# A change to a kernel

A Trainium2 kernel in raw Bass. Each change is traced through the code before it is run; then its result is given, and at the end why.

## The inputs

From the reference program:

~~~python
kernel_name = 'mk_recurrent_d1_jaxref_r8_f52d35'
~~~

The reference program's inputs, by name, type and shape:

~~~text
L0_attn_hidden_states: float32 [2, 1024, 512]
L0_attn_in_proj_w: float32 [512, 2048]
L0_attn_conv_w: float32 [1024, 4]
L0_attn_conv_b: float32 [1024]
L0_attn_x_proj_w: float32 [64, 1024]
L0_attn_dt_proj_w: float32 [1024, 32]
L0_attn_dt_bias: float32 [1024]
L0_attn_A_log: float32 [1024, 16]
L0_attn_D_param: float32 [1024]
L0_attn_out_proj_w: float32 [512, 1024]
L0_attn_dt_ln_w: float32 [32]
L0_attn_B_ln_w: float32 [16]
L0_attn_C_ln_w: float32 [16]
L0_ffn_gate_q: int32 [1376, 512]
L0_ffn_gate_scale: float32 [1376]
L0_ffn_gate_A: float32 [512, 32]
L0_ffn_gate_B: float32 [32, 1376]
L0_ffn_up_q: int32 [1376, 512]
L0_ffn_up_scale: float32 [1376]
L0_ffn_up_A: float32 [512, 32]
L0_ffn_up_B: float32 [32, 1376]
L0_ffn_down_q: int32 [512, 1376]
L0_ffn_down_scale: float32 [512]
L0_ffn_down_A: float32 [1376, 32]
L0_ffn_down_B: float32 [32, 512]
~~~

## The kernel

This version passes the check below. Parts that the changes do not touch are left out, as marked.

~~~python
from contextlib import ExitStack
import numpy as np
import concourse.bass as bass
from concourse import mybir
F32 = mybir.dt.float32
I32 = mybir.dt.int32
ALU = mybir.AluOpType
ACT = mybir.ActivationFunctionType
AX = mybir.AxisListType
P = 128
NB, L, H = 2, 1024, 512
D, NS, R, KC = 1024, 16, 32, 4
E = R + 2 * NS
I = 1376
IT = 11
IM = 126
HK, DB, TB = H // P, D // P, L // P
HALVES, DH = 2, DB // 2
CH = L // HALVES
JD = CH // P
LN_EPS, RMS_EPS = 1e-5, 1e-6
Q_ZERO, Q_STEP, LR_SCALE = 7.5, 0.005, 0.02
CW, CB, DTB, DP, AL = 0, KC, KC + 1, KC + 2, KC + 3
NCC = AL + NS
W_HALF = IT + DH
W_USES = DB + HALVES * W_HALF
FILL = 3
LATE = IT - FILL
STEPS = [("z", i, s) for i in range(DH) for s in range(2 * HK)] + [("d", j, s) for j in range(CH // P)
                                                                  for s in range(IT)]
QUARTERS = 4 * (NS - LATE)
REST = 6
def steps_of(p, h):
    steps = STEPS if h else STEPS[:-REST]
    return steps[len(steps) * p // QUARTERS:len(steps) * (p + 1) // QUARTERS]
def ends(p, h):
    done = []
    for kind, i, s in steps_of(p, h):
        if kind == "z" and s % HK == HK - 1:
            done.append(("z", i, s // HK))
        if kind == "d" and s == IT - 1:
            done.append(("d", i, 0))
    return done
SP_LATE = [("B", 9), ("Z", 0), ("B", 10), ("Z", 1), ("B", 11), ("z", 0, 0), ("Z", 2), ("z", 0, 1),
# ... lines 45 to 47 left out
T_ACT = TB + 2
T_DVE = HALVES * NS * TB
YA = 6
YG = 3
YD = TB - YA
Y_ORDER = [2, 0, 3, 4, 5, 1, 6, 7]
def y_order(n):
    return list(range(TB)) if n == NS - 1 else Y_ORDER
def y_pos(n, tb):
    return y_order(n).index(tb)
TD_HALF = (NS - 1) * YD + TB
TC_HALF = (NS - 1) * YA
SCRATCH = 2048
LR_USES = 3 * IT
QD = 3
def prepared(m):
    return range(IT * m // (DB - 1), IT * (m + 1) // (DB - 1)) if m + 1 < DB else range(0)
A_USES = DB
M_HALF = 2 * IT + 2 * DH + JD
TH_TURNS = [DH // 2 + JD // 2, DH // 2 + JD // 2 - 1, DH // 2, DH // 2, 1]
M_USES = HALVES * M_HALF + TB
def build(nc, x, w_in, chan, w_x, w_dt, ln_w, w_out, gu_q, gu_s, dn_q, dn_s, lr_a, lr_b, out):
    ctx = ExitStack()
    with ctx:
        def sb(name, shape, dt=F32):
            return ctx.enter_context(nc.sbuf_tensor(name, shape, dt))
        def sem(name):
            return ctx.enter_context(nc.semaphore(name))
        w_gu = nc.dram_tensor("w_gu_scratch", [IT, P, 2 * HK * IM], F32).ap()
        ss_rows = nc.dram_tensor("ss_rows_scratch", [NB, E, L], F32).ap()
        z_rows = nc.dram_tensor("z_scratch", [NB, DB, P, L], F32).ap()
        g_rows = nc.dram_tensor("g_scratch", [NB, L, H], F32).ap()
# ... lines 80 to 83 left out
        yT = sb("yT", [P, TB, DH * P])
# ... lines 85 to 89 left out
        w_dn = sb("w_dn", [P, IT, H])
# ... lines 91 to 93 left out
        cc = sb("cc", [P, DB, NCC])
        lnw = sb("lnw", [P, E])
        st = sb("st", [P, TB, 6])
        mv = sb("mv", [P, TB, 2])
        rs = sb("rs", [P, TB])
# ... lines 99 to 114 left out
        dt_flat = dt[:, :, :].rearrange("p a c -> p (a c)")
        dtx_flat = dtx[:, :, :].rearrange("p a c -> p (a c)")
        WT = 2 * HK * IM
        wf = hid_flat[:, 0:QD * WT].rearrange("p (t c) -> p t c", t=QD)
        qs = [a[:, t, 0:WT].bitcast(I32) for a in (ub, bn) for t in range(2)]
        la = hid_flat[0:3 * R, QD * WT:QD * WT + IT * IM]
        lb = dtx_flat[0:3 * R, 0:IT * IM]
        scales = dt_flat[:, 0:2 * IT * IM + H]
        w_is = w_ts[:, :, 0:HK * P].rearrange("p t (k j) -> p t k j", k=HK)
        hc = cc[:, :, CW:CB + 1]
        negA = cc[:, :, AL:AL + NS]
# ... lines 126 to 129 left out
        psA = ctx.enter_context(nc.psum_tensor("psA", [P, 2, L], F32))
        psT = ctx.enter_context(nc.psum_tensor("psT", [P, 2, 512], F32))
        psM = ctx.enter_context(nc.psum_tensor("psM", [P, 2, 512], F32))
        s_past = sem("s_past")
        s_const = sem("s_const")
        s_fc = sem("s_fc")
        s_ident = sem("s_ident")
        s_negA = sem("s_negA")
        s_prep = sem("s_prep")
        s_q = [sem(f"s_q{t}") for t in range(QD)]
        s_scl = sem("s_scl")
        s_lr = sem("s_lr")
        s_deq = sem("s_deq")
        s_lrr = sem("s_lrr")
        s_wst = [sem(f"s_wst{t}") for t in range(QD)]
        s_x = [sem("s_x0"), sem("s_x1")]
        s_st = sem("s_st")
        s_mv = sem("s_mv")
        s_std = sem("s_std")
        s_rstd = sem("s_rstd")
        s_nm = sem("s_nm")
        s_xn = sem("s_xn")
        s_tact = sem("s_T_act")
# ... lines 153 to 157 left out
        s_af = sem("s_A_free")
        s_mf = sem("s_M_free")
        s_w = [sem("s_w0"), sem("s_w1")]
        s_wp = sem("s_wp")
# ... lines 162 to 164 left out
        s_wx = sem("s_wx")
# ... lines 166 to 207 left out
        CREDITS = {
# ... lines 209 to 215 left out
        def t_use(b, j):
            return b * T_ACT + j
        def t_group(b, h, n, tb):
            return b * T_DVE + h * (NS * TB) + n * TB + tb
        def summed(b, h, n, tb):
            at = n * YD + tb if n < NS - 1 else (NS - 1) * YD + y_pos(n, tb)
            return (b * HALVES + h) * TD_HALF + at
        def by_dve(n, tb):
            return n == NS - 1 or tb < YD
        def ring(n, e):
            return (2 * n + e) % 3
        def copied(b, h, n, tb):
            return (b * HALVES + h) * TC_HALF + n * YA + tb - YD
        def gathered(b, h, n):
            return 16 * ((b * HALVES + h) * (NS - 2) + n)
        def a_use(b, j):
            return b * A_USES + j
        def w_use(b, off):
            return b * W_USES + off
        def landed(b, off):
            return b * (8 * W_USES) + 16 * (off // 2 + 1)
        def w_half(h, n):
            return DB + h * W_HALF + n
        def m_half(b, h, j):
            return b * M_USES + h * M_HALF + j
        def unit(b, h, n, i):
            return b * (HALVES * NS * DH) + h * NS * DH + n * DH + i
        def fg_use(b, h, n):
            return b * (HALVES * W_HALF) + h * W_HALF + n
        def m_late(b, h, kind, i, c):
            return m_half(b, h, 2 * IT + (2 * i + c if kind == "z" else 2 * DH + i))
        def th_done(b, h, kind, i, c):
            return (b * HALVES + h) * (IT + 2 * DH + JD) + IT + (2 * i + c if kind == "z" else 2 * DH + i) + 1
        def th_slot(h, kind, i, c):
            if kind == "d":
                return i % 2 if i + 1 < JD else 4
            if i % 2 == 0:
                return c
            off = w_half(h, IT + i)
            return 2 + (off + c) % 2
        def th_turn(kind, i):
            if kind == "d" and i + 1 == JD:
                return 0
            return i // 2 if kind == "z" else DH // 2 + i // 2
        def th_stored(b, h, t, n):
            return 16 * ((b * HALVES + h) * TH_TURNS[t] + n + 2)
        def soft_tmp(h, i):
            late = yc_pairs if h else [hb[:, DH, :], hb[:, DH + 3, :]]
            return dtx[:, i, :], ([ub[:, 0, :], ub[:, 1, :]] + late)[i]
        def log_tile(h, i):
            return psA[:, i, :] if i < 2 else soft_tmp(h, i)[1]
        def blk(b, h, i):
            return b * DB + h * DH + i
        def lr_bank(part):
            return psM[:, 1, :] if part == 0 else psT[:, part - 1, :]
        def b_loads(b, h, pair):
            return b * (16 * HALVES * NS // 2) + (16 * (h * NS // 2 + 1)) + pair * 16
        def give_credits(engine, name):
            for s, n in CREDITS[name]:
                engine.sem_inc(s, n)
        def after_wait(engine):
            engine.sem_inc(s_past, 1)
        block = ctx.enter_context(nc.Block())
        @block.sync
        def _(sp):
            give_credits(sp, "sync")
            def load_x(b):
                for c in range(HALVES):
                    sp.dma_start(yT[:, c * JD:(c + 1) * JD, :],
                                 x[b, c * CH:(c + 1) * CH, :].rearrange("(a p) h -> p a h", p=P)).then_inc(s_x[c], 16)
            def load_small():
                sp.dma_start(wx, w_x).then_inc(s_wx, 16)
                for c in range(HALVES):
                    sp.dma_start(wdt[c], w_dt[:, 0:DH * P]).then_inc(s_wdt, 16)
            def load_w_in(b, m):
                sp.wait_ge(s_wp, w_use(b, m) + 1)
                sp.dma_start(w_is[:, m % 2, :, :], w_in[m]).then_inc(s_w[m % 2], 16)
            def load_q(turn):
                t = turn % QD
                sp.wait_ge(s_deq, turn + 1)
                if turn % 2 == 0:
                    sp.dma_start(qs[t], gu_q[turn // 2]).then_inc(s_q[t], 16)
                else:
                    sp.dma_start(qs[t][0:IM, 0:H], dn_q[turn // 2]).then_inc(s_q[t], 16)
            load_x(0)
            sp.dma_start(cc[:, :, :], chan).then_inc(s_const, 16)
            sp.dma_start(lnw[:, :], ln_w.to_broadcast([P, E])).then_inc(s_const, 16)
            load_w_in(0, 0)
            sp.dma_start(scales[:, 0:2 * IT * IM], gu_s.to_broadcast([P, 2 * IT * IM])).then_inc(s_fc, 16)
            sp.dma_start(scales[:, 2 * IT * IM:], dn_s.to_broadcast([P, H])).then_inc(s_fc, 16)
            load_q(0)
            load_w_in(0, 1)
            for it in range(1, QD):
                load_q(it)
            sp.dma_start(la, lr_a).then_inc(s_fc, 16)
            sp.dma_start(lb, lr_b).then_inc(s_fc, 16)
            load_small()
            for b in range(NB):
                for m in range(DB):
                    if m + 2 < DB:
                        load_w_in(b, m + 2)
                    if b == 0:
                        for j in prepared(m):
                            for turn in range(2 * j + QD, min(2 * j + QD + 2, 2 * IT)):
                                load_q(turn)
                def load_g(n, off, t):
                    sp.wait_ge(s_wp, w_use(b, off) + 1)
                    sp.dma_start(w_ts[:, t, 0:WT], w_gu[n]).then_inc(s_w[t], 16)
                if b == 0:
                    for t in range(QD):
                        sp.wait_ge(s_wst[t], 16 + 16 * len(range(t, IT, QD)))
                for t in range(2):
                    load_g(t, w_half(0, t), t)
                sp.wait_ge(s_bc, b + 1)
                sp.dma_start(ss_rows[b, R:R + NS, :], ssB).then_inc(s_bst, 16)
                sp.wait_ge(s_tact, t_use(b, TB + 2) + 2)
                for c in range(HALVES):
                    sp.dma_start(ss_rows[b, 0:R, c * CH:(c + 1) * CH], ssT[c]).then_inc(s_bst, 16)
                sp.wait_ge(s_bst, 48 * b + 48)
                after_wait(sp)
                for h in range(HALVES):
                    def load_b(n, t):
                        sp.wait_ge(s_u, unit(b, h, n, 0) + 4)
                        sp.dma_start(bn[:, t, :], ss_rows[b, bass.ds(n + R, 1), :].to_broadcast([P, L])).then_inc(s_B[t], 16)
                    def load_z(i):
                        off = w_half(h, IT + i)
                        sp.wait_ge(s_wp, w_use(b, off) + 1)
                        sp.dma_start(w_is[:, off % 2, :, :], w_in[DB + h * DH + i]).then_inc(s_w[off % 2], 16)
                    def store(kind, i, c):
                        t = th_slot(h, kind, i, c)
                        sp.wait_ge(s_mf, m_late(b, h, kind, i, c) + 3)
                        if kind == "z":
                            place = z_rows[b, h * DH + i, :, c * CH:(c + 1) * CH]
                        else:
                            place = g_rows[b, (h * JD + i) * P:(h * JD + i + 1) * P, :]
                        sp.dma_start(place, th_tiles[t]).then_inc(s_ths[t], 16)
# ... lines 352 to 409 left out
        def _(pool):
            give_credits(pool, "gpsimd")
            pool.memset(ident[:, :], 0.0).then_inc(s_ident, 1)
            pool.wait_ge(s_ident, 1)
            pool.affine_select(out=ident[:, :], in_=ident[:, :], compare_op=ALU.not_equal, fill=1.0,
                               base=0, pattern=[[-1, P]], channel_multiplier=1).then_inc(s_ident, 1)
            def layer_norm(b):
                for tb in range(TB):
                    if tb % JD == 0:
                        pool.wait_ge(s_nm, HALVES * b + tb // JD + 1)
                        after_wait(pool)
                    pool.tensor_scalar(yT[:, tb, :], yT[:, tb, :], rs[:, tb:tb + 1], nm[:, tb:tb + 1],
                                       ALU.mult, ALU.add).then_inc(s_xn, 1)
            layer_norm(0)
            for b in range(NB):
                for h in range(HALVES):
                    def input(n, t, i):
                        pool.wait_ge(s_scan, unit(b, h, n, i) + 1)
                        pool.tensor_tensor(ub[:, i % 2, :], dtx[:, i, :], bn[:, t, :], ALU.mult).then_inc(s_u, 1)
                    if h == 0:
                        k = blk(b, h, 1)
                        e, w = soft_tmp(h, 1)
                        pool.wait_ge(s_e, k + 1)
                        pool.wait_ge(s_e1, k)
                        pool.tensor_scalar(w, e, 1.0, None, ALU.add).then_inc(s_e1, 1)
                    pool.wait_ge(s_B[0], b_loads(b, h, 0))
                    for i in range(DH):
                        pool.wait_ge(s_dtx, blk(b, h, i) + 1)
                        input(0, 0, i)
                    def gather_y(n, e):
                        pool.wait_ge(s_tcp, copied(b, h, n, YD + e * YG + YG))
                        pool.wait_ge(s_yacc[e], gathered(b, h, n - 1))
                        pool.dma_start(yT[:, YD + e * YG:YD + e * YG + YG, :].rearrange("p a c -> p (a c)"),
                                       yc[:, ring(n, e), :, :].rearrange("p a c -> p (a c)"),
                                       accum_op=ALU.add).then_inc(s_yacc[e], 16)
                    for n in range(1, NS):
                        pool.wait_ge(s_B[n % 2], b_loads(b, h, n // 2))
                        for i in range(DH):
                            input(n, n % 2, i)
                            if i == 1 and n > 2:
                                gather_y(n - 2, 1)
                            if i == DH - 1 and n > 1:
                                gather_y(n - 1, 0)
                    gather_y(NS - 2, 1)
                pool.wait_ge(s_xg, 16 * b + 16)
                after_wait(pool)
                def add_x(tb):
                    pool.wait_ge(s_mf, m_half(b, HALVES, 0) + tb + 3)
                    pool.tensor_tensor(xt[:, tb, :], xt[:, tb, :], gt[:, tb, :], ALU.add).then_inc(s_o, 1)
                for tb in range(TB):
                    add_x(tb)
                    if b + 1 < NB and tb == 2:
                        layer_norm(b + 1)
        @block.scalar
        def _(act):
            give_credits(act, "scalar")
            def layer_norm(b):
                for c in range(HALVES):
                    half = slice(c * JD, (c + 1) * JD)
                    act.wait_ge(s_mv, b * TB + (c + 1) * JD)
                    act.activation(rs[:, half], mv[:, half, 1], ACT.Sqrt, bias=LN_EPS).then_inc(s_std, 1)
                for tb in range(TB):
                    act.wait_ge(s_tfa, t_use(b, tb) + 1)
                    act.activation(xnT[:, :, tb * P:(tb + 1) * P],
                                   psT[:, tb % 2, :].rearrange("p (k t) -> p k t", k=HK),
                                   ACT.Copy).then_inc(s_tact, 1)
            layer_norm(0)
            act.wait_ge(s_const, 32)
            act.activation(negA, negA, ACT.Exp).then_inc(s_negA, 1)
            for b in range(NB):
                def start_conv(m):
                    act.wait_ge(s_wp, w_use(b, m) + 3)
                    act.wait_ge(s_xc, b * DB + m + 1)
                    act.activation(tmp[:, m % 2, :], psA[:, m % 2, :], ACT.Identity,
                                   bias=hc[:, m, KC:KC + 1], scale=hc[:, m, KC - 1:KC]).then_inc(s_acc, 1)
                act.wait_ge(s_prep, 1)
                act.wait_ge(s_y, b * DB + 1)
                start_conv(0)
                for m in range(DB):
                    act.wait_ge(s_af, a_use(b, m) + 3)
                    act.activation(xc[:, m, :], tmp[:, m % 2, :], ACT.Silu).then_inc(s_xc, 1)
                    if m + 1 < DB:
                        start_conv(m + 1)
                    if b == 0:
                        for j in prepared(m):
                            act.wait_ge(s_lrr, 3 * j + 5)
                            act.dma_start(w_gu[j], wf[:, j % QD, :]).then_inc(s_wst[j % QD], 16)
                act.activation(rs[:, 0:1], mv[:, 0:1, 1], ACT.Sqrt, bias=LN_EPS).then_inc(s_past, 1)
                act.wait_ge(s_xp, b + 1)
                act.activation(xr, psM[:, 0, :], ACT.Copy).then_inc(s_xr, 1)
                v = psT[:, 0, :].rearrange("p (a c e) -> p c a e", c=2, e=E)
                act.wait_ge(s_xt, b + 1)
                act.activation(sq, v, ACT.Square).then_inc(s_sq, 1)
                act.wait_ge(s_ms, 2 * b + 2)
                act.activation(ms[:, :, 0:1], ms[:, :, 0:1], ACT.Sqrt, bias=RMS_EPS, scale=1.0 / R).then_inc(s_rms, 1)
                act.activation(ms[:, :, 1:3], ms[:, :, 1:3], ACT.Sqrt, bias=RMS_EPS, scale=1.0 / NS).then_inc(s_rms, 1)
                act.activation(rs[:, 0:1], mv[:, 0:1, 1], ACT.Exp, scale=-1.0).then_inc(s_past, 1)
                for t in range(2):
                    act.wait_ge(s_tfa, t_use(b, TB + t) + 1)
                    act.activation(ssT[t], psT[t * R:(t + 1) * R, t, :], ACT.Copy).then_inc(s_tact, 1)
                for h in range(HALVES):
# ... lines 511 to 523 left out
                    def exp_abs(h, i):
                        k = blk(b, h, i)
                        e, w = soft_tmp(h, i)
                        act.wait_ge(s_abs, k + 1)
                        act.activation(e, e, ACT.Exp, scale=-1.0).then_inc(s_e, 1)
# ... lines 529 to 537 left out
                    def log(h, i):
                        k = blk(b, h, i)
                        act.wait_ge(s_e1, k + 1)
                        if i > 1:
                            act.wait_ge(s_nd, k + 1)
                        act.activation(log_tile(h, i), soft_tmp(h, i)[1], ACT.Ln).then_inc(s_ln, 1)
                    def decay(n, i):
                        act.wait_ge(s_scan, unit(b, h, n, i) + 1)
                        act.activation(psA[:, i % 2, :], dt[:, i, :], ACT.Exp,
                                       scale=negA[:, h * DH + i, bass.ds(n, 1)]).then_inc(s_a, 1)
                    def tanh_gate(n, t):
                        act.wait_ge(s_fg, fg_use(b, h, n) + 1)
                        act.activation(th[0:IM, t, :], psM[0:IM, 0, :], ACT.Tanh, scale=0.5).then_inc(s_th, 1)
# ... lines 551 to 565 left out
                    def ahead(n):
                        tanh_gate(n, n % 2)
# ... lines 568 to 640 left out
        def _(pe):
            give_credits(pe, "tensor")
            def layer_norm(b, tb):
                pe.wait_ge(s_xn, b * TB + tb + 1)
                pe.wait_ge(s_tact, t_use(b, tb) + 1)
                for k in range(HK):
                    mm = pe.transpose(psT[:, tb % 2, k * P:(k + 1) * P], yT[:, tb, k * P:(k + 1) * P], ident[:, :])
                mm.then_inc(s_tfa, 1)
            def in_proj(t, dst, c):
                for k in range(HK):
                    mm = pe.matmul(psA[:, dst, c * 512:(c + 1) * 512], w_is[:, t, k, :],
                                   xnT[:, k, c * 512:(c + 1) * 512], start=(k == 0), stop=(k == HK - 1))
                return mm
            def low_rank(j):
                pe.wait_ge(s_lrr, 3 * j + 3)
                at = slice(j * IM, (j + 1) * IM)
                rows = slice(2 * R, 3 * R)
                pe.matmul(lr_bank(2)[0:IM, :], la[rows, at], lb[rows, 0:H], start=True, stop=True).then_inc(s_lr, 1)
                for k in range(HK):
                    for gu in range(2):
                        rows = slice(gu * R, (gu + 1) * R)
                        mm = pe.matmul(lr_bank(gu)[:, k * IM:(k + 1) * IM], la[rows, k * P:(k + 1) * P],
                                       lb[rows, at], start=True, stop=True)
                        if k == HK - 1:
                            mm.then_inc(s_lr, 1)
            def gate_up(b, h, n, t, q, land):
# ... lines 667 to 675 left out
                if q % 2 == 1:
                    mm.then_inc(s_fg if gu == 0 else s_wp, 1)
            pe.wait_ge(s_ident, 2)
            for tb in range(TB):
                layer_norm(0, tb)
            for b in range(NB):
                def x_part(m):
                    pe.wait_ge(s_w[m % 2], landed(b, m))
                    pe.wait_ge(s_af, a_use(b, m) + 1)
                    for c in range(HALVES):
                        if m == 0:
                            pe.wait_ge(s_tact, t_use(b, (c + 1) * JD) + 2)
                        mm = in_proj(m % 2, m % 2, c)
                    mm.then_inc(s_wp, 1)
                def x_proj(k):
                    pe.wait_ge(s_xc, b * DB + k + 3)
                    for c in range(2):
                        mm = pe.matmul(psM[c * E:(c + 1) * E, 0, :], wx[:, k, :], xc[:, k, c * CH:(c + 1) * CH],
                                       start=(k == 0), stop=(k == DB - 1))
                    return mm
                x_part(0)
                if b == 0:
                    pe.wait_ge(s_fc, 64)
                pe.wait_ge(s_wx, 16 * b + 16)
                pe.wait_ge(s_mf, b * M_USES + 2)
                if b == 0:
                    low_rank(0)
                for m in range(DB):
                    if m + 1 < DB:
                        x_part(m + 1)
                    if b == 0:
                        for j in prepared(m):
                            if j + 1 < IT:
                                low_rank(j + 1)
                    if m > 0:
                        x_proj(m - 1)
                x_proj(DB - 1).then_inc(s_xp, 1)
                if b == 0:
                    pe.wait_ge(s_lrr, LR_USES + 3)
                pe.wait_ge(s_xr, b + 1)
                for a in range(JD):
# ... lines 717 to 727 left out
                def turn_b_rows():
                    pe.wait_ge(s_sn, 2 * b + 2)
                    for a in range(TB):
                        mm = pe.transpose(psT[0:NS, a // JD, a % JD * P:(a % JD + 1) * P], ssm[:, a, R:R + NS],
                                          ident[:, :])
                    mm.then_inc(s_bt, 1)
# ... lines 734 to 747 left out
                    def turn_back(i):
                        pe.wait_ge(s_tdve, summed(b, h, 0, 0))
                        pe.wait_ge(s_ybr, blk(b, h - 1, i) + 1)
                        for tb in range(TB):
                            mm = pe.transpose(psT[:, tb // 4, tb % 4 * P:(tb % 4 + 1) * P],
                                              yT[:, tb, i * P:(i + 1) * P], ident[:, :])
                        mm.then_inc(s_yb, 1)
# ... lines 755 to 793 left out
                    def ahead(n):
                        for q in range(4):
                            gate_up(b, h, n, w_half(h, n) % 2, q, landed(b, w_half(h, n)))
# ... lines 797 to 858 left out
        def _(dve):
            give_credits(dve, "vector")
            def stt(out, in0, scalar, in1, op0, op1):
                return dve.scalar_tensor_tensor(out=out, in0=in0, scalar=scalar, in1=in1, op0=op0, op1=op1)
            psT_row = psT[:, :, :].rearrange("p a c -> p (a c)")
            def statistics(b, c):
                dve.wait_ge(s_x[c], 16 * b + 16)
                for tb in range(c * JD, (c + 1) * JD):
                    dve.bn_stats(st[:, tb, :], yT[:, tb, :]).then_inc(s_st, 1)
                for tb in range(c * JD, (c + 1) * JD):
                    dve.wait_ge(s_st, b * TB + tb + 1)
                    dve.bn_aggr(mv[:, tb, :], st[:, tb, :]).then_inc(s_mv, 1)
            def scale_shift(b, c):
                k, half = HALVES * b + c, slice(c * JD, (c + 1) * JD)
                dve.wait_ge(s_std, k + 1)
                dve.reciprocal(rs[:, half], rs[:, half]).then_inc(s_rstd, 1)
                dve.wait_ge(s_rstd, k + 1)
                stt(nm[:, half], mv[:, half, 0], -1.0, rs[:, half], ALU.mult, ALU.mult).then_inc(s_nm, 1)
            def dequantise(j):
                t, turn = j % QD, 2 * j
                dve.wait_ge(s_q[turn % QD], 16 * (turn // QD) + 16)
                dve.wait_ge(s_wst[t], 16 * (j // QD) + 16)
                for gu in range(2):
                    sl = slice(gu * HK * IM, (gu + 1) * HK * IM)
                    at = (2 * j + gu) * IM
                    scale = scales[:, at:at + IM].rearrange("p (k i) -> p k i", k=1).to_broadcast([P, HK, IM])
                    ins = stt(wf[:, t, sl].rearrange("p (k i) -> p k i", k=HK),
                              qs[turn % QD][:, sl].rearrange("p (k i) -> p k i", k=HK), -Q_ZERO, scale, ALU.add, ALU.mult)
                ins.then_inc(s_deq, 1)
                turn += 1
                dve.wait_ge(s_q[turn % QD], 16 * (turn // QD) + 16)
                stt(w_dn[0:IM, j, :], qs[turn % QD][0:IM, 0:H], -Q_ZERO, scales[0:IM, 2 * IT * IM:], ALU.add,
                    ALU.mult).then_inc(s_deq, 1)
            def add_low_rank(j):
                dve.wait_ge(s_deq, 2 * j + 2 + QD)
                for gu in range(2):
                    w = wf[:, j % QD, gu * HK * IM:(gu + 1) * HK * IM]
                    dve.wait_ge(s_lr, 3 * j + gu + 2)
                    stt(w, lr_bank(gu)[:, 0:HK * IM], LR_SCALE, w, ALU.mult, ALU.add).then_inc(s_lrr, 1)
                w = w_dn[0:IM, j, :]
                stt(w, lr_bank(2)[0:IM, :], LR_SCALE, w, ALU.mult, ALU.add).then_inc(s_lrr, 1)
            psT_row = psT[:, :, :].rearrange("p a c -> p (a c)")
            for c in range(HALVES):
                statistics(0, c)
                scale_shift(0, c)
            dve.wait_ge(s_negA, 1)
            dve.tensor_scalar(negA, negA, -1.0, None, ALU.mult).then_inc(s_prep, 1)
            dve.wait_ge(s_fc, 64)
            dve.tensor_scalar(scales, scales, Q_STEP, None, ALU.mult).then_inc(s_scl, 1)
            dve.wait_ge(s_scl, 1)
            for b in range(NB):
                def conv(m, t):
                    dve.wait_ge(s_acc, b * DB + m + 1)
                    for k in range(KC - 2, -1, -1):
                        lag = KC - 1 - k
                        if k < KC - 2:
                            dve.wait_ge(s_tap, b * (2 * DB) + 2 * m + lag - 1)
                        ins = stt(tmp[:, t, lag:L], psA[:, t, 0:L - lag], hc[:, m, k:k + 1], tmp[:, t, lag:L],
                                  ALU.mult, ALU.add)
                        ins.then_inc(s_tap if k else s_af, 1)
                for m in range(DB):
                    conv(m, m % 2)
                    if b == 0:
                        for j in prepared(m):
                            dequantise(j)
                            add_low_rank(j)
                dve.wait_ge(s_sq, b + 1)
                sq_rows = sq.rearrange("p c a e -> p (c a) e")
                dve.tensor_reduce(ms[:, :, 0:1], sq_rows[:, :, 0:R], AX.X, ALU.add).then_inc(s_ms, 1)
                dve.tensor_reduce(ms[:, :, 1:3], sq_rows[:, :, R:E].rearrange("p a (g n) -> p a g n", g=2), AX.X,
                                  ALU.add).then_inc(s_ms, 1)
                dve.tensor_tensor(ssm[:, :, :].rearrange("p (c a) e -> p c a e", c=2),
                                  psT[:, 0, :].rearrange("p (a c e) -> p c a e", c=2, e=E),
                                  lnw[:, :].rearrange("p (c a e) -> p c a e", c=1, a=1).to_broadcast([P, 2, JD, E]),
                                  ALU.mult).then_inc(s_xpr, 1)
                dve.wait_ge(s_rms, 2 * b + 2)
                dve.reciprocal(ms[:, :, :], ms[:, :, :]).then_inc(s_rinv, 1)
# ... lines 936 to 944 left out
                for h in range(HALVES + 1):
                    def lost(h, i):
                        k = blk(b, h, i)
                        e, w = soft_tmp(h, i)
                        dve.wait_ge(s_e1, k + 1)
                        stt(e, w, -1.0, e, ALU.add, ALU.subtract).then_inc(s_nd, 1)
                        dve.wait_ge(s_nd, k + 1)
                        dve.wait_ge(s_dtr, k + 1)
                        dve.tensor_tensor(dt[:, i, :], dt[:, i, :], e, ALU.subtract).then_inc(s_rl, 1)
                    def relu(i):
                        k = blk(b, 0, i)
                        dve.wait_ge(s_abs, k + 1)
                        dve.tensor_scalar(dt[:, i, :], psA[:, i % 2, :], cc[:, i, DTB:DTB + 1], 0.0,
                                          ALU.add, ALU.max).then_inc(s_dtr, 1)
                    def drive(i):
                        k = blk(b, h, i)
                        dve.wait_ge(s_rl, k + 1)
                        dve.wait_ge(s_ln, k + 1)
                        dve.tensor_tensor(dt[:, i, :], log_tile(h, i), dt[:, i, :], ALU.add).then_inc(s_dt, 1)
                        dve.wait_ge(s_dt, k + 1)
                        dve.tensor_tensor(dtx[:, i, :], dt[:, i, :], xc[:, h * DH + i, :], ALU.mult).then_inc(s_dtx, 1)
                    def finish_y(i):
                        k, m = blk(b, h - 1, i), (h - 1) * DH + i
                        dve.wait_ge(s_yb, k + 1)
                        stt(xc[:, m, :], xc[:, m, :], cc[:, m, DP:DP + 1], psT_row, ALU.mult, ALU.add).then_inc(s_ybr, 1)
                        dve.wait_ge(s_zl, 16 * blk(b, h, 0))
                        dve.wait_ge(s_ybr, k + 2)
                        stt(xc[:, m, :], xc[:, m, :], 0.5, tmp[:, i, :], ALU.mult, ALU.mult).then_inc(s_y, 1)
                    def scan(n, t, i):
                        dve.wait_ge(s_a, unit(b, h, n, i) + 1)
                        dve.wait_ge(s_u, unit(b, h, n, i) + 9)
                        if i == 0 and n > 1:
                            dve.wait_ge(s_tfd, t_group(b, h, n - 1, 0))
                        dve.tensor_tensor_scan(hb[:, t * DH + i, :], psA[:, i % 2, :], ub[:, i % 2, :], 0.0,
                                               ALU.mult, ALU.add).then_inc(s_scan, 1)
# ... lines 980 to 992 left out
                    def silu_gate(n, t):
                        dve.wait_ge(s_th, (b * HALVES + h) * (IT + 2 * DH + JD) + n + 1)
                        stt(th[0:IM, t, :], th[0:IM, t, :], 1.0, psM[0:IM, 0, :], ALU.add, ALU.mult).then_inc(s_mf, 1)
                    def hidden(n, t):
                        dve.wait_ge(s_wp, w_use(b, n + w_half(h, 0)) + 3)
                        dve.wait_ge(s_mf, m_half(b, h, 2 * n) + 3)
                        stt(hid[0:IM, n, :], th[0:IM, t, :], 0.5, psM[0:IM, 1, :], ALU.mult, ALU.mult).then_inc(s_mf, 1)
                    def silu_late(h, kind, i, c):
                        t, bank = th_slot(h, kind, i, c), c if kind == "z" else i % 2
                        dve.wait_ge(s_th, th_done(b, h, kind, i, c))
                        stt(th_tiles[t], th_tiles[t], 1.0, psM[:, bank, :], ALU.add, ALU.mult).then_inc(s_mf, 1)
# ... lines 1004 to 1017 left out
                    if h == 0:
# ... lines 1019 to 1025 left out
                        silu_gate(0, 0)
                        lost(0, 3)
                        dve.wait_ge(s_out, b * (TB * 16) + 16)
                        hidden(0, 0)
                        drive(0)
                        drive(1)
                        scan(0, 0, 0)
# ... lines 1033 to 1084 left out
                for tb in range(TB):
                    dve.wait_ge(s_sp, b * TB + tb + 1)
                    stt(gt[:, tb, :], psM[:, tb % 2, :], 0.5, gt[:, tb, :], ALU.mult, ALU.mult).then_inc(s_mf, 1)
                    if b + 1 < NB and tb == 2:
                        for c in range(HALVES):
                            statistics(b + 1, c)
                    if b + 1 < NB and tb == 3:
                        for c in range(HALVES):
                            scale_shift(b + 1, c)
def kernel(**inputs):
    import concourse.bacc as bacc
    from concourse.bass_utils import run_bass_kernel_spmd
    def arr(name):
        return np.asarray(inputs[name])
    def pad(a, axis):
        width = [(0, 0)] * a.ndim
        width[axis] = (0, IT * IM - I)
        return np.pad(a, width)
    def wide(a):
        return np.pad(a, ((0, 0), (0, IT * IM - a.shape[1])))
    def per_channel(a):
        return a.reshape(DB, P, -1).transpose(1, 0, 2)
    def ffn_in(q):
        return pad(q, 0).reshape(IT, IM, HK, P).transpose(0, 3, 2, 1)
    A, F = "L0_attn_", "L0_ffn_"
    gu = ("gate", "up")
    data = {
        "x": arr(A + "hidden_states"),
        "w_in": arr(A + "in_proj_w").reshape(HK, P, 2 * DB, P).transpose(2, 1, 0, 3),
        "chan": np.concatenate([per_channel(arr(A + n)) for n in ("conv_w", "conv_b", "dt_bias", "D_param", "A_log")], 2),
        "w_x": per_channel(arr(A + "x_proj_w").T),
        "w_dt": arr(A + "dt_proj_w").T,
        "ln_w": np.concatenate([arr(A + n) for n in ("dt_ln_w", "B_ln_w", "C_ln_w")])[None],
        "w_out": per_channel(arr(A + "out_proj_w").T),
        "gu_q": np.stack([ffn_in(arr(F + n + "_q")) for n in gu], 2).reshape(IT, P, 2 * HK * IM),
        "gu_s": np.stack([pad(arr(F + n + "_scale"), 0).reshape(IT, IM) for n in gu], 1).reshape(1, -1),
        "dn_q": pad(arr(F + "down_q").T, 0).reshape(IT, IM, H),
        "dn_s": arr(F + "down_scale")[None],
        "lr_a": np.concatenate([wide(arr(F + n + "_A").T) for n in gu] + [wide(arr(F + "down_A").T)]),
        "lr_b": np.concatenate([wide(arr(F + n + "_B")) for n in gu] + [wide(arr(F + "down_B"))]),
    }
    data = {f"{n}_dram": np.ascontiguousarray(a) for n, a in data.items()}
    nc = bacc.Bacc("TRN2", target_bir_lowering=False, num_devices=1, dynamic_dma_scratch_size=SCRATCH)
    args = [nc.dram_tensor(n, a.shape, mybir.dt.from_np(a.dtype), kind="ExternalInput").ap() for n, a in data.items()]
    args.append(nc.dram_tensor("out_dram", (NB, L, H), F32, kind="ExternalOutput").ap())
    build(nc, *args)
    r = run_bass_kernel_spmd(nc, [data], core_ids=[0])
    return r.results[0]["out_dram"]
~~~

## The check

Each version is built for the chip and then run in the instruction-level simulator with its race detector on. The run must end, and the outputs must be finite and agree with the reference within bounds. A version can fail by a data race, a semaphore race, a deadlock, NaN or inf, wrong values, a read of memory that it has not written, or a refusal by the build. The simulator fills memory that was never written with NaN and refuses most reads of bytes that still belong to an earlier tile. The race detector takes semaphore waits and drains, with what follows from them, as order. Queue order serves between TensorE's matmuls and transposes, except in the row-tile case below; on another engine it does not order a compute instruction's write after an earlier compute instruction's read, whatever the distance. It also counts as data races, when nothing orders them, two engines on one PSUM bank and 32-partition quadrant, reads included; two matmuls from different row tiles of one tiling mode into one bank and quadrant; and two Pool instructions in which different Q7 cores both read or both write the same 16 partitions, the cores being counted from each operand's start partition. A wait on an engine's compute instruction covers its earlier compute instructions. Most reads of SBUF or PSUM bytes last written under another tensor's name are refused, padding included.

## Change 1, to the kernel above

~~~diff
--- before.py
+++ after.py
@@ -61,7 +61,11 @@
 LR_USES = 3 * IT
 QD = 3
 def prepared(m):
-    return range(IT * m // (DB - 1), IT * (m + 1) // (DB - 1)) if m + 1 < DB else range(0)
+    first = [0, 1, 3, 4, 6, 7, 9, 10, IT]
+    return range(first[m], first[m + 1])
+QX = 4
+QB = TB // QX
+EARLY = 4 * 2 * IM
 A_USES = DB
 M_HALF = 2 * IT + 2 * DH + JD
 TH_TURNS = [DH // 2 + JD // 2, DH // 2 + JD // 2 - 1, DH // 2, DH // 2, 1]
@@ -119,7 +123,7 @@
         qs = [a[:, t, 0:WT].bitcast(I32) for a in (ub, bn) for t in range(2)]
         la = hid_flat[0:3 * R, QD * WT:QD * WT + IT * IM]
         lb = dtx_flat[0:3 * R, 0:IT * IM]
-        scales = dt_flat[:, 0:2 * IT * IM + H]
+        scales = dt_flat[:, 0:H + 2 * IT * IM]
         w_is = w_ts[:, :, 0:HK * P].rearrange("p t (k j) -> p t k j", k=HK)
         hc = cc[:, :, CW:CB + 1]
         negA = cc[:, :, AL:AL + NS]
@@ -132,7 +136,8 @@
         psM = ctx.enter_context(nc.psum_tensor("psM", [P, 2, 512], F32))
         s_past = sem("s_past")
         s_const = sem("s_const")
-        s_fc = sem("s_fc")
+        s_fac = [sem("s_fac0"), sem("s_fac1")]
+        s_lab = [sem("s_lab0"), sem("s_lab1")]
         s_ident = sem("s_ident")
         s_negA = sem("s_negA")
         s_prep = sem("s_prep")
@@ -142,7 +147,7 @@
         s_deq = sem("s_deq")
         s_lrr = sem("s_lrr")
         s_wst = [sem(f"s_wst{t}") for t in range(QD)]
-        s_x = [sem("s_x0"), sem("s_x1")]
+        s_x = [sem(f"s_x{q}") for q in range(QX)]
         s_st = sem("s_st")
         s_mv = sem("s_mv")
         s_std = sem("s_std")
@@ -270,6 +275,8 @@
             return psM[:, 1, :] if part == 0 else psT[:, part - 1, :]
         def b_loads(b, h, pair):
             return b * (16 * HALVES * NS // 2) + (16 * (h * NS // 2 + 1)) + pair * 16
+        def stored(t):
+            return 16 + 16 * len(range(t, IT, QD))
         def give_credits(engine, name):
             for s, n in CREDITS[name]:
                 engine.sem_inc(s, n)
@@ -280,9 +287,9 @@
         def _(sp):
             give_credits(sp, "sync")
             def load_x(b):
-                for c in range(HALVES):
-                    sp.dma_start(yT[:, c * JD:(c + 1) * JD, :],
-                                 x[b, c * CH:(c + 1) * CH, :].rearrange("(a p) h -> p a h", p=P)).then_inc(s_x[c], 16)
+                for q in range(QX):
+                    sp.dma_start(yT[:, q * QB:(q + 1) * QB, :],
+                                 x[b, q * QB * P:(q + 1) * QB * P, :].rearrange("(a p) h -> p a h", p=P)).then_inc(s_x[q], 16)
             def load_small():
                 sp.dma_start(wx, w_x).then_inc(s_wx, 16)
                 for c in range(HALVES):
@@ -297,19 +304,20 @@
                     sp.dma_start(qs[t], gu_q[turn // 2]).then_inc(s_q[t], 16)
                 else:
                     sp.dma_start(qs[t][0:IM, 0:H], dn_q[turn // 2]).then_inc(s_q[t], 16)
+            sp.dma_start(cc[:, :, :], chan).then_inc(s_const, 16)
             load_x(0)
-            sp.dma_start(cc[:, :, :], chan).then_inc(s_const, 16)
-            sp.dma_start(lnw[:, :], ln_w.to_broadcast([P, E])).then_inc(s_const, 16)
             load_w_in(0, 0)
-            sp.dma_start(scales[:, 0:2 * IT * IM], gu_s.to_broadcast([P, 2 * IT * IM])).then_inc(s_fc, 16)
-            sp.dma_start(scales[:, 2 * IT * IM:], dn_s.to_broadcast([P, H])).then_inc(s_fc, 16)
+            sp.dma_start(scales[:, 0:H], dn_s.to_broadcast([P, H])).then_inc(s_fac[0], 16)
+            sp.dma_start(scales[:, H:H + EARLY], gu_s[:, 0:EARLY].to_broadcast([P, EARLY])).then_inc(s_fac[0], 16)
             load_q(0)
             load_w_in(0, 1)
-            for it in range(1, QD):
-                load_q(it)
-            sp.dma_start(la, lr_a).then_inc(s_fc, 16)
-            sp.dma_start(lb, lr_b).then_inc(s_fc, 16)
+            load_q(1)
+            sp.dma_start(la[:, 0:H], lr_a[:, 0:H]).then_inc(s_lab[0], 16)
+            sp.dma_start(lb[:, 0:H], lr_b[:, 0:H]).then_inc(s_lab[0], 16)
+            load_q(2)
+            sp.dma_start(scales[:, H + EARLY:], gu_s[:, EARLY:].to_broadcast([P, 2 * IT * IM - EARLY])).then_inc(s_fac[1], 16)
             load_small()
+            sp.dma_start(lnw[:, :], ln_w.to_broadcast([P, E])).then_inc(s_const, 16)
             for b in range(NB):
                 for m in range(DB):
                     if m + 2 < DB:
@@ -318,14 +326,19 @@
                         for j in prepared(m):
                             for turn in range(2 * j + QD, min(2 * j + QD + 2, 2 * IT)):
                                 load_q(turn)
+                        if m == 0:
+                            sp.dma_start(la[:, H:], lr_a[:, H:]).then_inc(s_lab[1], 16)
+                            sp.dma_start(lb[:, H:], lr_b[:, H:]).then_inc(s_lab[1], 16)
                 def load_g(n, off, t):
                     sp.wait_ge(s_wp, w_use(b, off) + 1)
                     sp.dma_start(w_ts[:, t, 0:WT], w_gu[n]).then_inc(s_w[t], 16)
+                for t in range(2):
+                    if b == 0:
+                        sp.wait_ge(s_wst[t], 32)
+                    load_g(t, w_half(0, t), t)
                 if b == 0:
                     for t in range(QD):
-                        sp.wait_ge(s_wst[t], 16 + 16 * len(range(t, IT, QD)))
-                for t in range(2):
-                    load_g(t, w_half(0, t), t)
+                        sp.wait_ge(s_wst[t], stored(t))
                 sp.wait_ge(s_bc, b + 1)
                 sp.dma_start(ss_rows[b, R:R + NS, :], ssB).then_inc(s_bst, 16)
                 sp.wait_ge(s_tact, t_use(b, TB + 2) + 2)
@@ -415,8 +428,8 @@
                                base=0, pattern=[[-1, P]], channel_multiplier=1).then_inc(s_ident, 1)
             def layer_norm(b):
                 for tb in range(TB):
-                    if tb % JD == 0:
-                        pool.wait_ge(s_nm, HALVES * b + tb // JD + 1)
+                    if tb % QB == 0:
+                        pool.wait_ge(s_nm, QX * b + tb // QB + 1)
                         after_wait(pool)
                     pool.tensor_scalar(yT[:, tb, :], yT[:, tb, :], rs[:, tb:tb + 1], nm[:, tb:tb + 1],
                                        ALU.mult, ALU.add).then_inc(s_xn, 1)
@@ -464,19 +477,22 @@
         def _(act):
             give_credits(act, "scalar")
             def layer_norm(b):
-                for c in range(HALVES):
-                    half = slice(c * JD, (c + 1) * JD)
-                    act.wait_ge(s_mv, b * TB + (c + 1) * JD)
-                    act.activation(rs[:, half], mv[:, half, 1], ACT.Sqrt, bias=LN_EPS).then_inc(s_std, 1)
+                for q in range(QX):
+                    part = slice(q * QB, (q + 1) * QB)
+                    act.wait_ge(s_mv, b * TB + (q + 1) * QB)
+                    act.activation(rs[:, part], mv[:, part, 1], ACT.Sqrt, bias=LN_EPS).then_inc(s_std, 1)
                 for tb in range(TB):
                     act.wait_ge(s_tfa, t_use(b, tb) + 1)
                     act.activation(xnT[:, :, tb * P:(tb + 1) * P],
                                    psT[:, tb % 2, :].rearrange("p (k t) -> p k t", k=HK),
                                    ACT.Copy).then_inc(s_tact, 1)
+            act.wait_ge(s_const, 16)
+            act.activation(negA, negA, ACT.Exp).then_inc(s_negA, 1)
             layer_norm(0)
-            act.wait_ge(s_const, 32)
-            act.activation(negA, negA, ACT.Exp).then_inc(s_negA, 1)
             for b in range(NB):
+                def store_weights(j):
+                    act.wait_ge(s_lrr, 3 * j + 5)
+                    act.dma_start(w_gu[j], wf[:, j % QD, :]).then_inc(s_wst[j % QD], 16)
                 def start_conv(m):
                     act.wait_ge(s_wp, w_use(b, m) + 3)
                     act.wait_ge(s_xc, b * DB + m + 1)
@@ -490,13 +506,15 @@
                     act.activation(xc[:, m, :], tmp[:, m % 2, :], ACT.Silu).then_inc(s_xc, 1)
                     if m + 1 < DB:
                         start_conv(m + 1)
-                    if b == 0:
+                    if b == 0 and m + 1 < DB:
                         for j in prepared(m):
-                            act.wait_ge(s_lrr, 3 * j + 5)
-                            act.dma_start(w_gu[j], wf[:, j % QD, :]).then_inc(s_wst[j % QD], 16)
+                            store_weights(j)
                 act.activation(rs[:, 0:1], mv[:, 0:1, 1], ACT.Sqrt, bias=LN_EPS).then_inc(s_past, 1)
                 act.wait_ge(s_xp, b + 1)
                 act.activation(xr, psM[:, 0, :], ACT.Copy).then_inc(s_xr, 1)
+                if b == 0:
+                    for j in prepared(DB - 1):
+                        store_weights(j)
                 v = psT[:, 0, :].rearrange("p (a c e) -> p c a e", c=2, e=E)
                 act.wait_ge(s_xt, b + 1)
                 act.activation(sq, v, ACT.Square).then_inc(s_sq, 1)
@@ -653,6 +671,10 @@
                 return mm
             def low_rank(j):
                 pe.wait_ge(s_lrr, 3 * j + 3)
+                if j == 0:
+                    pe.wait_ge(s_lab[0], 32)
+                if j == H // IM:
+                    pe.wait_ge(s_lab[1], 32)
                 at = slice(j * IM, (j + 1) * IM)
                 rows = slice(2 * R, 3 * R)
                 pe.matmul(lr_bank(2)[0:IM, :], la[rows, at], lb[rows, 0:H], start=True, stop=True).then_inc(s_lr, 1)
@@ -679,34 +701,33 @@
             for tb in range(TB):
                 layer_norm(0, tb)
             for b in range(NB):
-                def x_part(m):
-                    pe.wait_ge(s_w[m % 2], landed(b, m))
-                    pe.wait_ge(s_af, a_use(b, m) + 1)
-                    for c in range(HALVES):
-                        if m == 0:
-                            pe.wait_ge(s_tact, t_use(b, (c + 1) * JD) + 2)
-                        mm = in_proj(m % 2, m % 2, c)
-                    mm.then_inc(s_wp, 1)
+                def x_part(m, c):
+                    if c == 0:
+                        pe.wait_ge(s_w[m % 2], landed(b, m))
+                        pe.wait_ge(s_af, a_use(b, m) + 1)
+                    if m == 0:
+                        pe.wait_ge(s_tact, t_use(b, (c + 1) * JD) + 2)
+                    mm = in_proj(m % 2, m % 2, c)
+                    if c == HALVES - 1:
+                        mm.then_inc(s_wp, 1)
                 def x_proj(k):
                     pe.wait_ge(s_xc, b * DB + k + 3)
                     for c in range(2):
                         mm = pe.matmul(psM[c * E:(c + 1) * E, 0, :], wx[:, k, :], xc[:, k, c * CH:(c + 1) * CH],
                                        start=(k == 0), stop=(k == DB - 1))
                     return mm
-                x_part(0)
-                if b == 0:
-                    pe.wait_ge(s_fc, 64)
-                pe.wait_ge(s_wx, 16 * b + 16)
+                for c in range(HALVES):
+                    x_part(0, c)
                 pe.wait_ge(s_mf, b * M_USES + 2)
-                if b == 0:
-                    low_rank(0)
                 for m in range(DB):
-                    if m + 1 < DB:
-                        x_part(m + 1)
-                    if b == 0:
-                        for j in prepared(m):
-                            if j + 1 < IT:
-                                low_rank(j + 1)
+                    steps = list(prepared(m)) if b == 0 else []
+                    for c in range(HALVES):
+                        if m + 1 < DB:
+                            x_part(m + 1, c)
+                        if c < len(steps):
+                            low_rank(steps[c])
+                    if m == 1:
+                        pe.wait_ge(s_wx, 16 * b + 16)
                     if m > 0:
                         x_proj(m - 1)
                 x_proj(DB - 1).then_inc(s_xp, 1)
@@ -861,15 +882,15 @@
             def stt(out, in0, scalar, in1, op0, op1):
                 return dve.scalar_tensor_tensor(out=out, in0=in0, scalar=scalar, in1=in1, op0=op0, op1=op1)
             psT_row = psT[:, :, :].rearrange("p a c -> p (a c)")
-            def statistics(b, c):
-                dve.wait_ge(s_x[c], 16 * b + 16)
-                for tb in range(c * JD, (c + 1) * JD):
+            def statistics(b, q):
+                dve.wait_ge(s_x[q], 16 * b + 16)
+                for tb in range(q * QB, (q + 1) * QB):
                     dve.bn_stats(st[:, tb, :], yT[:, tb, :]).then_inc(s_st, 1)
-                for tb in range(c * JD, (c + 1) * JD):
+                for tb in range(q * QB, (q + 1) * QB):
                     dve.wait_ge(s_st, b * TB + tb + 1)
                     dve.bn_aggr(mv[:, tb, :], st[:, tb, :]).then_inc(s_mv, 1)
-            def scale_shift(b, c):
-                k, half = HALVES * b + c, slice(c * JD, (c + 1) * JD)
+            def scale_shift(b, q):
+                k, half = QX * b + q, slice(q * QB, (q + 1) * QB)
                 dve.wait_ge(s_std, k + 1)
                 dve.reciprocal(rs[:, half], rs[:, half]).then_inc(s_rstd, 1)
                 dve.wait_ge(s_rstd, k + 1)
@@ -880,14 +901,14 @@
                 dve.wait_ge(s_wst[t], 16 * (j // QD) + 16)
                 for gu in range(2):
                     sl = slice(gu * HK * IM, (gu + 1) * HK * IM)
-                    at = (2 * j + gu) * IM
+                    at = H + (2 * j + gu) * IM
                     scale = scales[:, at:at + IM].rearrange("p (k i) -> p k i", k=1).to_broadcast([P, HK, IM])
                     ins = stt(wf[:, t, sl].rearrange("p (k i) -> p k i", k=HK),
                               qs[turn % QD][:, sl].rearrange("p (k i) -> p k i", k=HK), -Q_ZERO, scale, ALU.add, ALU.mult)
                 ins.then_inc(s_deq, 1)
                 turn += 1
                 dve.wait_ge(s_q[turn % QD], 16 * (turn // QD) + 16)
-                stt(w_dn[0:IM, j, :], qs[turn % QD][0:IM, 0:H], -Q_ZERO, scales[0:IM, 2 * IT * IM:], ALU.add,
+                stt(w_dn[0:IM, j, :], qs[turn % QD][0:IM, 0:H], -Q_ZERO, scales[0:IM, 0:H], ALU.add,
                     ALU.mult).then_inc(s_deq, 1)
             def add_low_rank(j):
                 dve.wait_ge(s_deq, 2 * j + 2 + QD)
@@ -898,14 +919,21 @@
                 w = w_dn[0:IM, j, :]
                 stt(w, lr_bank(2)[0:IM, :], LR_SCALE, w, ALU.mult, ALU.add).then_inc(s_lrr, 1)
             psT_row = psT[:, :, :].rearrange("p a c -> p (a c)")
-            for c in range(HALVES):
-                statistics(0, c)
-                scale_shift(0, c)
+            def step_scales(part, lo, hi, loads):
+                dve.wait_ge(s_fac[part], 16 * loads)
+                dve.tensor_scalar(scales[:, lo:hi], scales[:, lo:hi], Q_STEP, None, ALU.mult).then_inc(s_scl, 1)
+                dve.wait_ge(s_scl, part + 1)
             dve.wait_ge(s_negA, 1)
             dve.tensor_scalar(negA, negA, -1.0, None, ALU.mult).then_inc(s_prep, 1)
-            dve.wait_ge(s_fc, 64)
-            dve.tensor_scalar(scales, scales, Q_STEP, None, ALU.mult).then_inc(s_scl, 1)
-            dve.wait_ge(s_scl, 1)
+            statistics(0, 0)
+            scale_shift(0, 0)
+            statistics(0, 1)
+            for q in range(2, QX):
+                statistics(0, q)
+                scale_shift(0, q - 1)
+            scale_shift(0, QX - 1)
+            step_scales(0, 0, H + EARLY, 2)
+            dequantise(0)
             for b in range(NB):
                 def conv(m, t):
                     dve.wait_ge(s_acc, b * DB + m + 1)
@@ -920,7 +948,10 @@
                     conv(m, m % 2)
                     if b == 0:
                         for j in prepared(m):
-                            dequantise(j)
+                            if j == EARLY // (2 * IM):
+                                step_scales(1, H + EARLY, H + 2 * IT * IM, 1)
+                            if j > 0:
+                                dequantise(j)
                             add_low_rank(j)
                 dve.wait_ge(s_sq, b + 1)
                 sq_rows = sq.rearrange("p c a e -> p (c a) e")
@@ -1026,6 +1057,9 @@
                         silu_gate(0, 0)
                         lost(0, 3)
                         dve.wait_ge(s_out, b * (TB * 16) + 16)
+                        if b == 0:
+                            for t in range(QD):
+                                dve.wait_ge(s_wst[t], stored(t))
                         hidden(0, 0)
                         drive(0)
                         drive(1)
@@ -1086,11 +1120,11 @@
                     dve.wait_ge(s_sp, b * TB + tb + 1)
                     stt(gt[:, tb, :], psM[:, tb % 2, :], 0.5, gt[:, tb, :], ALU.mult, ALU.mult).then_inc(s_mf, 1)
                     if b + 1 < NB and tb == 2:
-                        for c in range(HALVES):
-                            statistics(b + 1, c)
+                        for q in range(QX):
+                            statistics(b + 1, q)
                     if b + 1 < NB and tb == 3:
-                        for c in range(HALVES):
-                            scale_shift(b + 1, c)
+                        for q in range(QX):
+                            scale_shift(b + 1, q)
 def kernel(**inputs):
     import concourse.bacc as bacc
     from concourse.bass_utils import run_bass_kernel_spmd
~~~

### Trace

1. Hunks in order.
- `prepared` becomes a table. `QX=4`, `QB=2` and `EARLY=1008` are new.
- `scales` now holds the down scales first, then the gate/up scales.
- `s_fc` splits into `s_fac[0..1]` and `s_lab[0..1]`. `s_x` grows to four.
- `stored(t)` is a new helper.
- SP: x loads in quarters, `chan` first, `lnw` last, factors in pieces. `load_g` is gated by `s_wst[t] >= 32`.
- Pool, ACT and DVE layer norm work by quarters.
- ACT: the `negA` Exp moves ahead of `layer_norm(0)`, and its `s_const` wait goes from 32 to 16. `store_weights(10)` moves after `xr`.
- PE: `x_part` is split by c, `low_rank` is interleaved, and the `s_wx` wait moves to m == 1.
- DVE: `step_scales`, an early `dequantise(0)`, new `s_wst` waits before `hidden(0,0)`, and quarters in the tail.

2. `prepared`: m=0 gives [0], m=1 [1,2], m=3 [4,5], m=6 [9], m=7 [10]. Index m+1 is at most 8 and the table has nine entries. SP's turns for j are 2j+3 and 2j+4. j=9 gives 21 only and j=10 gives none, so turns 3 to 21 are each loaded once.

3. Scales. The slice is 512 + 2772 = 3284 columns, within dt's 4096. For j=3, gu=1, `at` = 512+882 = 1394 and it ends at 1520 = H+EARLY. j=4 starts at 1520, and `step_scales(1, ...)` runs at j == 4 before `dequantise(4)`. `s_fac[0]` gets two DMAs and is waited at 32; `s_fac[1]` gets one and is waited at 16. `s_scl` reaches 1, then 2, and each is waited. All scale columns are loaded and stepped before use.

4. Factors. `low_rank(3)` reads la and lb columns 378:504, below 512, besides 0:512. `low_rank(4)` reads 504:630 and waits `s_lab[1] >= 32` (H // IM = 4). `s_lab[0]` gets exactly two DMAs and is waited at 32. No partial wait occurs here.

5. Could the new PE order deadlock?
- At m=0: `x_part(1,0)`, `low_rank(0)`, `x_part(1,1)`. `low_rank(0)` waits `s_lrr >= 3`, which is credit.
- At m=1: `x_part(2,0)` needs conv(0). `low_rank(1)` needs `s_lrr` 6, after `add_low_rank(0)`. `low_rank(2)` needs 9, after `add_low_rank(1)`. DVE runs conv(1), then j=1, then j=2. conv(1) needs `x_part(1)`, already issued.
- SP's turn 5 waits `s_deq` 6, the first increment of `dequantise(1)`, and `dequantise(2)` then uses it.
- At m=7: `low_rank(10)` waits 33, then x_proj(6) and x_proj(7) follow.

ACT's `store_weights(10)` waits `s_lrr` 35 after `xr`, whose wait on `s_xp` does not depend on that store. No cycle is found.

6. PSUM. `low_rank` writes psT banks 0 and 1 and psM bank 1. `x_part` writes psA and `x_proj` writes psM bank 0. The row groups at partitions 0, 32 and 64 go to three different banks. Before `low_rank(0)`, `x_part(0,1)` waited `s_tact` 10, so the eight ACT copies out of psT are done. No bank conflict arises there.

7. `s_wst` and `load_g`. Credit 16 plus store t makes 32. The next store on that semaphore is j=t+3, and its `dequantise` waits 32 first, so its increments cannot stand in. w_gu[t] has therefore landed. The later loads follow the `stored(t)` waits. `hidden(0,0)` overwrites the staging area in `hid` only after its own `stored(t)` waits.

8. Layer norm quarters. `s_std`, `s_rstd` and `s_nm` each rise four per batch. Pool waits `QX * b + tb // QB + 1`: 1, 2, 3, 4 in batch 0 and 5 to 8 in batch 1. The DVE order 0, 1, 2, shift 1, 3, shift 2, shift 3 feeds ACT's q in order. Each `s_x[q]` gets one DMA per batch. This closes.

9. `s_wx`. The first reader of `wx` is `x_proj(0)` at m == 1, and the wait stands just before it. The batch 1 reload is in omitted lines.

10. `s_const`. Two DMAs still increment it: `cc ... .then_inc(s_const, 16)` first on SP, and `lnw ... .then_inc(s_const, 16)` after `load_small()`. ACT now does `act.wait_ge(s_const, 16)`. Can `lnw`'s increments help meet it? Between the two DMAs, SP waits `s_wp` 1 and 2 and `s_deq` 1, 2 and 3. Those are start credits: `low_rank`'s partner `add_low_rank` waits `2 * j + 2 + QD`, and `start_conv` waits `w_use + 3`. None of them involves the landing of `cc`, so both DMAs can be in flight at once. The Trainium skill ("DMA: Bandwidth & Descriptors") states that each engine adds its own +1, that completion is not FIFO per issuing engine, and that with two DMAs on one semaphore a wait for 16 can pass before the first has landed. For example, 15 parts of `cc` plus 1 of `lnw` make 16. The old wait at 32 took both in full. The suspicion stands: different increments can meet this wait, and `negA`, inside `cc`, may be read before its last part lands.

11. Who now orders the landing of `lnw`? Its reader is DVE's `ssm` product, which waits `s_sq`. That chain goes back through ACT, whose old 32 wait covered `lnw`. No printed line now waits `s_const >= 32`. The later `s_lab[1]` wait counts other DMAs on the same queue. The read of `lnw` thus has no wait on its own load's count, as far as the printed lines show. CREDITS and the lines around 936 are omitted; the old 32 equals the two loads, so no credit belongs there.

12. Weighing. The `s_const >= 16` wait is met first, at the head of ACT's stream: two unordered DMAs can both feed it, which is a semaphore race. The read of `lnw` comes much later, at the first `ssm`. The other changed places close. The forecast is a failure by semaphore race.

Verdict before the run: it fails with a semaphore race (chance of passing: 10 in 100).

### Result

The version failed with a semaphore race.

~~~text
SemaphoreRace: SP (I-81) increments semaphore 101:s_const from 16 to 32 and is not ordered after Activation (I-1774)'s wait for it >= 16, which can be met by SP (I-58) (incremented it to 16) and also by this update: on hardware the wait may pass after either.
~~~

## Trying a fix

Step 10 found this fault: I-1774 is ACT's `s_const >= 16`, I-58 the `cc` load and I-81 the `lnw` load raising 16 to 32. The two loads get separate counts, and `ssm`, the reader of `lnw`, gets its own wait, which a return to 32 would place ahead of the layer norm.

~~~diff
--- before.py
+++ after.py
@@ -137,4 +137,5 @@
         s_past = sem("s_past")
         s_const = sem("s_const")
+        s_lnw = sem("s_lnw")
         s_fac = [sem("s_fac0"), sem("s_fac1")]
         s_lab = [sem("s_lab0"), sem("s_lab1")]
@@ -318,5 +319,5 @@
             sp.dma_start(scales[:, H + EARLY:], gu_s[:, EARLY:].to_broadcast([P, 2 * IT * IM - EARLY])).then_inc(s_fac[1], 16)
             load_small()
-            sp.dma_start(lnw[:, :], ln_w.to_broadcast([P, E])).then_inc(s_const, 16)
+            sp.dma_start(lnw[:, :], ln_w.to_broadcast([P, E])).then_inc(s_lnw, 16)
             for b in range(NB):
                 for m in range(DB):
@@ -959,4 +960,5 @@
                 dve.tensor_reduce(ms[:, :, 1:3], sq_rows[:, :, R:E].rearrange("p a (g n) -> p a g n", g=2), AX.X,
                                   ALU.add).then_inc(s_ms, 1)
+                dve.wait_ge(s_lnw, 16)
                 dve.tensor_tensor(ssm[:, :, :].rearrange("p (c a) e -> p c a e", c=2),
                                   psT[:, 0, :].rearrange("p (a c e) -> p c a e", c=2, e=E),
~~~

Only the `cc` load now feeds `s_const`, so 16 means that all of `chan` has landed. Only the `lnw` load feeds `s_lnw`, and DVE waits for its full 16 before `ssm`; in batch 1 the wait already holds. SP issues that load without needing DVE's later work, so no cycle arises. One more semaphore is used, which should fit. The main risk is a second fault in the reordered start that touches left-out lines. Chance of passing: 84 in 100.

The patched version passed the check.

The run confirms that the two loads on separate semaphores pass the check; the patched version was not run on a chip. The patch cures the fault: it adds one semaphore and one wait at the `lnw` read, and gives up no part of the change. Putting `lnw` on `s_fac[1]`, with that wait raised to 32, is another place; it was not run. The `s_lnw` wait was not tested alone, so its need is not proven by the run.

## Why change 1 failed

The rule that decides the case is in the message: an increment that can also meet a wait for at least a count must be ordered after that wait or after the increments it counted. On one semaphore, 16 does not say which load has landed; the Trainium skill ("DMA: Bandwidth & Descriptors") gives the ground. Before the change, the wait for 32 needed both loads in full.

By that page a chip can be harmed too: `negA` may be read before its last part of `cc` has landed. Not run.

The trace in hindsight. The forecast was right, and step 10 decided it. Step 11's point, the `lnw` read with no printed wait on its own load's count, is not in the message, which names only the race on `s_const`. The patched version waits for that load on `s_lnw`, so no run showed what the missing wait alone would give. Step 8's list of the DVE order leaves out `scale_shift(0, 0)`, which stands between `statistics(0, 0)` and `statistics(0, 1)`; its conclusion holds.

Steps 5, 6, 7 and 10 rest on the left-out `CREDITS`, inferred from waits such as `2 * j + 2 + QD`. The pass of the patched version settles the doubts about deadlock, banks, scales and `s_wst` for the simulator, as those lines are unchanged in it.

To carry over. When a change lowers a wait on a semaphore that several DMAs increment, check that each increment which the wait no longer counts is ordered after that wait or after the increments that it counts, and find which later reader relied on the old, full count.
